# A change to a kernel

A Trainium2 kernel in Tile for eight cores. Each change is traced through the code before it is run; then its result is given, and at the end why.

## The inputs

From the reference program:

~~~python
kernel_name = 'mk_macaron_d1_jaxref_r8_110c62'
~~~

The reference program's inputs, by name, type and shape, before any split over the cores:

~~~text
L0_attn_hidden_states: bfloat16 [1, 2048, 128]
L0_attn_Wq: bfloat16 [128, 128]
L0_attn_Wk: bfloat16 [128, 128]
L0_attn_Wv: bfloat16 [128, 128]
L0_attn_Wg: bfloat16 [128, 128]
L0_attn_Wo: bfloat16 [128, 128]
L0_attn_sk_w1: bfloat16 [128, 16]
L0_attn_sk_w2: bfloat16 [16, 256]
L0_attn_sk_b2: bfloat16 [256]
L0_attn_sv_w1: bfloat16 [128, 16]
L0_attn_sv_w2: bfloat16 [16, 256]
L0_attn_sv_b2: bfloat16 [256]
L0_attn_gnorm_w: bfloat16 [32]
L0_ffn_shared_gate: bfloat16 [256, 128]
L0_ffn_shared_up: bfloat16 [256, 128]
L0_ffn_shared_down: bfloat16 [128, 256]
L0_ffn_gate_w: bfloat16 [8, 128, 256]
L0_ffn_up_w: bfloat16 [8, 128, 256]
L0_ffn_down_w: bfloat16 [8, 256, 128]
L0_ffn_router_w: bfloat16 [8, 128]
L0_ffn_routing_bias: bfloat16 [8]
~~~

## The kernel

This version passes the check below. Parts that the changes do not touch are left out, as marked.

~~~python
import ml_dtypes
import numpy as np
import concourse.bass as bass
from concourse import mybir
F32 = mybir.dt.float32
F32R = mybir.dt.float32r
BF16 = mybir.dt.bfloat16
F16 = mybir.dt.float16
ALU = mybir.AluOpType
ACT = mybir.ActivationFunctionType
AX = mybir.AxisListType
NCORES = 8
T = 256
D = 128
NE = 9
SH = 8
GROUPS = [list(range(8))]
EXP_LO = float(np.exp(-64.0))
KCOS, KSIN, QCOS, QSIN, B4, B2, ONES, TAB_N = 0, 64, 128, 384, 640, 644, 646, 774
BLK, B4T, CTAB_N = 0, 128, 256
def input_shard_spec():
    return {"L0_attn_hidden_states": (None, ("core_a", "core_b", "hbm"), None)}
def _table():
    half = 16
    inv = (1.0 / 10000.0 ** (np.arange(half, dtype=np.float32) / half)).astype(np.float32)
    tab = np.zeros((NCORES, 128, TAB_N), np.float32)
    p = np.arange(128)
    for r in range(NCORES):
        pos = (r * T + np.arange(T)).astype(np.float32)
        ang = (pos[:, None] * inv[None, :]).astype(np.float32)
        c = np.concatenate([np.cos(ang), np.cos(ang)], 1)
        s = np.concatenate([-np.sin(ang), np.sin(ang)], 1)
        for tt in range(2):
            tab[r, :, KCOS + tt * 32:KCOS + tt * 32 + 32] = c[tt * 128:tt * 128 + 128]
            tab[r, :, KSIN + tt * 32:KSIN + tt * 32 + 32] = s[tt * 128:tt * 128 + 128]
        scale = np.float32(32 ** -0.5)
        tab[r, :, QCOS:QCOS + T] = np.tile(c.T, (4, 1)) * scale
        tab[r, :, QSIN:QSIN + T] = np.tile(s.T, (4, 1)) * scale
        tab[r, :, B4:B4 + 4] = (p[:, None] // 32) == np.arange(4)[None, :]
        tab[r, :, B2:B2 + 2] = (p[:, None] // 64) == np.arange(2)[None, :]
        tab[r, :8, ONES:ONES + 128] = (np.arange(8) < r)[:, None]
    return tab
def _const():
    tab = np.zeros((128, CTAB_N), np.float32)
    p = np.arange(128)
    tab[:, BLK:BLK + 128] = ((p[:, None] // 32) == (p[None, :] // 32)) / 32.0
    tab[:4, B4T:B4T + 128] = np.arange(4)[:, None] == (p[None, :] // 32)
    return tab
def _prefix():
    pre = np.zeros((NCORES, 8, 16, 6, 128), np.float32)
    for r in range(NCORES):
        for p in range(16):
            for g in range(2):
                for h in range(4):
                    pre[r, :r, p, g, 32 * h + 16 * g + p] = 1.0
            for g in range(4):
                for j in range(2):
                    pre[r, :r, p, 2 + g, 64 * j + 16 * g + p] = 1.0
    return pre.reshape(NCORES, 128, 768)
def _select():
    sel = np.zeros((16, 8, 128), np.float32)
    for k in range(16):
        sel[k, k % 8] = 0.5
    return sel.astype(ml_dtypes.bfloat16)
def kernel(tc, ins, outs):
    nc = tc.nc
    f = {k[3:]: v for k, v in ins.items()}
    out = outs[0]
    x_d = f["attn_hidden_states"]
    last = {}
    with (
        tc.sbuf_pool(name="const", bufs=1) as cp,
        tc.sbuf_pool(name="work", bufs=2) as wp,
        tc.psum_pool(name="pm", bufs=1) as pm,
        tc.psum_pool(name="pacc", bufs=1) as pacc,
    ):
        def single(shape, dt, name):
            return cp.tile(shape, dt, name=name)
        turn = [0]
        def bank(name, shape=(128, 512), dt=F32, slot=None):
            if slot is None:
                slot, turn[0] = turn[0], (turn[0] + 1) % 7
            if slot == "acc":
                return pacc.tile(list(shape), dt, name=name, tag="acc")
            return pm.tile(list(shape), dt, name=name, tag=f"mm{slot}")
        def mm(o, l, r, start=True, stop=True, **kw):
            return nc.tensor.matmul(o, lhsT=l, rhs=r, start=start, stop=stop, skip_group_check=True, **kw)
        E = mybir.EngineType
        by_hand = {E.PE, E.DVE, E.Activation, E.Pool}
# ... lines 90 to 101 left out
        rb_bf = single([1, 8], BF16, "rb_bf")
        nc.sync.dma_start(rb_bf[:], f["ffn_routing_bias"][:].unsqueeze(0))
        sg_bf = single([128, 2, D], BF16, "sg_bf")
        su_bf = single([128, 2, D], BF16, "su_bf")
# ... lines 106 to 113 left out
        down = single([128, NE, 2, D], F32R, "down")
        ident = single([128, 128], F32, "ident")
        nhalf = single([128, 2], F32, "nhalf")
        nc.gpsimd.memset(ident[:], 0.0)
        nc.gpsimd.affine_select(out=ident[:], in_=ident[:], compare_op=ALU.not_equal, fill=1.0,
                                            base=0, pattern=[[-1, 128]], channel_multiplier=1)
        nc.gpsimd.memset(nhalf[:], -0.5)
        nc.gpsimd.dma_start(gate[:, 4:8], f["ffn_gate_w"][4:8].rearrange(gu))
        busy_w = single([128, 512], BF16, "busy_w")
        nc.vector.memset(busy_w[:], 0.0)
        def busy(n, slot=None):
            if n == 0:
                return
            ps = bank("busy", slot=slot)
            for _ in range(n):
                mm(ps[:], busy_w[:, 0:128], busy_w[:])
        def fill(n, slot):
            if n == 0:
                return
            ps = bank("fill", (128, 128), slot=slot)
            for _ in range(n):
                mm(ps[:], busy_w[:, 0:128], busy_w[:, 0:128])
# ... lines 136 to 144 left out
        ones_m = single([128, 128], F32R, "ones_m")
        nc.vector.tensor_scalar(ones_m[:], ones[:], 1.0 / 128, None, ALU.mult)
        eps_row = single([1, T], F32R, "eps_row")
        for i in range(2):
            nc.vector.tensor_scalar(eps_row[:, i * 128:i * 128 + 128], ones[0:1, :], 128e-5, None, ALU.mult)
        nones_m = single([128, 128], F32R, "nones_m")
        nc.vector.tensor_scalar(nones_m[:], ones[:], -1.0 / 128, None, ALU.mult)
        xT0 = wp.tile([128, T], F32R, name="xT0", tag="xr", bufs=1)
        x320 = wp.tile([128, T], F32, name="x320", tag="x32", bufs=1)
        mv = single([128, 2, 2], F32, "mv")
        sts = [wp.tile([128, 6], F32, name=f"st{a}", tag="st") for a in range(2)]
# ... lines 156 to 159 left out
        rs = single([128, 2], F32, "rs")
        nc.vector.tensor_scalar(rs[:], mv[:, :, 1], 1e-5, None, ALU.add)
        nc.gpsimd.tensor_tensor(rs[:], rs[:], nhalf[:], op=ALU.pow)
        nc.gpsimd.dma_start(up[:, 0:4], f["ffn_up_w"][0:4].rearrange(gu))
# ... lines 164 to 167 left out
        cmat = single([128, 128], F32R, "cmat")
        nc.gpsimd.tensor_scalar(cmat[:], ident[:], -1.0 / 128, None, ALU.add)
        nc.vector.tensor_copy(ident_bf[:], ident[:])
        nc.vector.tensor_copy(ident_h[:], ident[:])
        rw32 = single([8, D], F32, "rw32")
        nc.vector.tensor_copy(rw32[:], rw_bf[:])
        for e in range(4):
            nc.scalar.copy(gate[:, e], gate_bf[:, e])
        halves = [slice(0, 128), slice(128, 256)]
        rwT = single([128, 8], F32, "rwT")
        prw = bank("prw")
        nc.tensor.transpose(prw[:, 0:8], rw32[:], ident[0:8, 0:8])
        xn = single([128, 2, D], F32, "xn")
        pts = []
        for a in range(2):
            nc.vector.tensor_scalar(xn[:, a], x_bf[:, a], mv[:, a, 0:1], rs[:, a:a + 1], ALU.subtract, ALU.mult)
            pts.append(bank(f"pt{a}", (128, 128)))
            nc.tensor.transpose(pts[a][:], xn[:, a], ident[:])
        nc.vector.tensor_copy(rwT[:], prw[:, 0:8])
        nc.scalar.copy(x320[:, halves[0]], pts[0][:])
        nc.vector.tensor_copy(x320[:, halves[1]], pts[1][:])
        psh = []
        for i, src in enumerate((sg_bf, su_bf)):
            psh.append(bank(f"psh{i}", (128, 2, 128), BF16))
            for c in range(2):
                nc.tensor.transpose(psh[i][:, c], src[:, c], ident_bf[:])
        nc.scalar.copy(gate[:, SH].rearrange("h (p c) -> h c p", c=2), psh[0][:])
        nc.vector.tensor_copy(xT0[:, halves[0]], pts[0][:])
        nc.scalar.copy(xT0[:, halves[1]], pts[1][:])
        nc.scalar.activation(up[:, SH].rearrange("h (p c) -> h c p", c=2), psh[1][:], ACT.Copy, scale=0.5)
        x0T = single([128, T], BF16, "x0T")
        def early_pe():
            ps = bank("psd", (128, 4, 128), BF16, slot="acc")
            for c in range(2):
                nc.tensor.transpose(ps[:, c], sd_bf[:].rearrange("h (p c) -> h c p", c=2)[:, c], ident_bf[:])
            for a in range(2):
                nc.tensor.transpose(ps[:, 2 + a], x_bf[:, a], ident_bf[:])
            return ps
        def early_copy(ps):
            nc.scalar.copy(down[:, SH], ps[:, 0:2])
            nc.scalar.copy(x0T[:], ps[:, 2:4].rearrange("p a t -> p (a t)"))
        def ffn(xT, x32, res, tag, late):
            at = {"lg": 1, "g8": 3, "g0": 4, "u8": 5, "g1": 6, "g2": 0, "g3": 2, "u0": 1, "pwT": 3, "g4": 4, "wb0": 6, "wb1": 5, "wb2": 2,
# ... lines 211 to 214 left out
            for a in range(2):
                mm(lg[:, a * 8:a * 8 + 8], x32[:, halves[a]], rwT[:], start=False)
            sgs = {}
            hhs = {}
            xws = {SH: xT, 0: xT}
            gs = {}
            def gates(e, act=True):
                g = gs[e] = bank(f"g{tag}{e}", slot=at[f"g{e}"])
                for c in range(2):
                    mm(g[:, c * 256:c * 256 + 256], gate[:, e].rearrange("h (p c) -> h c p", c=2)[:, c], xT[:], start=(c == 0))
                if act:
                    silu(e)
            def silu(e):
                sgs[e] = wp.tile([128, 512], F32, name=f"sg{tag}{e}", tag="sg", bufs=NE)
                last["act"] = nc.scalar.activation(sgs[e][:], gs[e][:], ACT.Silu).ins
            def ups(e, split=False):
                u = bank(f"u{tag}{e}", slot=at[f"u{e}"])
                for c in range(2):
                    mm(u[:, c * 256:c * 256 + 256], up[:, e].rearrange("h (p c) -> h c p", c=2)[:, c], xws[e][:], start=(c == 0))
                hhs[e] = wp.tile([128, 2, T], F32R, name=f"h{tag}{e}", tag="h", bufs=6)
                if split:
                    for c in range(2):
                        nc.vector.tensor_tensor(hhs[e][:, c], sgs[e][:, c * 256:c * 256 + 256], u[:, c * 256:c * 256 + 256], op=ALU.mult)
                else:
                    nc.vector.tensor_tensor(hhs[e][:].rearrange("p c t -> p (c t)"), sgs[e][:], u[:], op=ALU.mult)
            def downs(e, last_e=False):
                for c in range(2):
                    mm(acc[:], down[:, e, c], hhs[e][:, c], start=False, stop=(last_e and c == 1))
            p = wp.tile([128, 2, 8], F32, name="p" + tag, tag="rp")
            top = wp.tile([128, 2, 8], F32, name="top" + tag, tag="rtop")
            wm = wp.tile([128, 2, 8], F32, name="wm" + tag, tag="rwm")
            sm = wp.tile([128, 2], F32, name="sm" + tag, tag="rsm")
            w = wp.tile([128, 2, 8], F32, name="w" + tag, tag="rw")
            w16 = wp.tile([128, 2, 16], BF16, name="w16" + tag, tag="rw16")
            wT = wp.tile([16, T], BF16, name="wT" + tag, tag="wT")
# ... lines 250 to 257 left out
            nc.vector.reciprocal(sm[:], sm[:])
            rc = sm[:].unsqueeze(2).to_broadcast([128, 2, 8])
            nc.vector.tensor_tensor(w16[:, :, 0:8], wm[:], rc, op=ALU.mult)
            nc.vector.tensor_tensor(w[:], wm[:], rc, op=ALU.mult)
# ... lines 262 to 267 left out
            early_copy(early_pe())
            silu(2)
            silu(3)
            pwT = bank("pwT" + tag, (16, T), BF16, slot=at["pwT"])
            wbs = {}
            def wb(pair):
                b = bank(f"wb{tag}{pair}", (128, 2, 256), slot=at[f"wb{pair}"])
                for j in range(2):
                    mm(b[:, j], sel[:, 2 * pair + j], wT[:], start=(j == 0))
                wbs[2 * pair], wbs[2 * pair + 1] = b[:, 0], b[:, 1]
                return b
            def wb_copy(pair, b):
                t = wp.tile([128, 2, 256], F32, name=f"wbs{tag}{pair}", tag="wbs", bufs=3)
                nc.scalar.copy(t[:], b[:])
                wbs[2 * pair], wbs[2 * pair + 1] = t[:, 0], t[:, 1]
            def xw(e, eng):
                t = wp.tile([128, T], F32R, name=f"xw{tag}{e}", tag="xw", bufs=8)
                last[e] = eng.tensor_tensor(t[:], xT[:].bitcast(F32), wbs[e], op=ALU.mult).ins
                xws[e] = t
            for a in range(2):
                nc.tensor.transpose(pwT[:, halves[a]], w16[:, a], ident_bf[:])
            nc.vector.tensor_copy(wT[:], pwT[:])
            ups(0)
# ... lines 291 to 296 left out
            wb_copy(2, wb(2))
            silu(5)
            ups(1)
            ups(2)
# ... lines 301 to 304 left out
            acc = pacc.tile([128, T], F32, name="acc" + tag, tag="acc")
# ... lines 306 to 337 left out
        nc.sync.dma_start(w2_bf[:, 1], f["attn_sv_w2"][:, :])
        nc.sync.dma_start(b2[0:1, 0], f["attn_sk_b2"][:].unsqueeze(0))
        nc.sync.dma_start(b2[0:1, 1], f["attn_sv_b2"][:].unsqueeze(0))
        wo_bf = single([128, D], BF16, "wo_bf")
        nc.sync.dma_start(wo_bf[:], f["attn_Wo"][:, :])
        gn_bf = single([128, 1], BF16, "gn_bf")
        for h in range(4):
            nc.sync.dma_start(gn_bf[32 * h:32 * h + 32, :], f["attn_gnorm_w"][:].unsqueeze(1))
        tab = single([128, TAB_N], F32, "tab")
        nc.sync.dma_start(tab[:], nc.inline_tensor(_table(), name="tabd")[bass.ds(spid, 1)].rearrange("o p c -> p (o c)"))
        pre32 = single([128, 6, 128], F32, "pre32")
        nc.sync.dma_start(pre32[:].rearrange("p g c -> p (g c)"),
                          nc.inline_tensor(_prefix(), name="pred")[bass.ds(spid, 1)].rearrange("o p c -> p (o c)"))
        ctab = single([128, CTAB_N], F32, "ctab")
        nc.sync.dma_start(ctab[:], nc.inline_tensor(_const(), name="ctabd")[:, :])
        up_bf = single([128, NE, 256], BF16, "up_bf")
# ... lines 354 to 364 left out
        def prep():
            pw1 = bank("pw1", (16, 2, 128), BF16, slot=2)
            for i in range(2):
                nc.tensor.transpose(pw1[:, i], w1_bf[:, i], ident_bf[:])
            nc.scalar.preload_act_table_set("natural_log_exp_and_others")
            nc.scalar.copy(w1T[:], pw1[:])
        def slot_bias(i, a, slot):
            if i == 0:
                psl0.append(bank(f"psl0{a}", (128, 256), slot=slot))
                o = psl0[a][:]
            else:
                if a == 0:
                    psl1.append(bank("psl1", (128, 2, 256), slot=slot))
                o = psl1[0][:, a]
            mm(o, ones_bf[0:2, :], b2[:, i], start=(i == 0 or a == 0), stop=False)
        psl0, psl1 = [], []
        def prep0():
            pw12 = bank("pw12", (128, 2, 256), slot=4)
            for i in range(2):
                mm(pw12[:, i], w1T[:, i], w2_bf[:, i], start=(i == 0))
            nc.vector.tensor_copy(w12[:], pw12[:])
            fill(1, 1)
        def prep1():
            slot_bias(0, 0, 0)
        def prep2():
            slot_bias(0, 1, 4)
            fill(6, 1)
            slot_bias(1, 0, 1)
            slot_bias(1, 1, 1)
# ... lines 394 to 400 left out
        nc.gpsimd.tensor_copy(gn[:], gn_bf[:])
        nc.gpsimd.tensor_tensor(wog[:], wo_bf[:], gn[:].to_broadcast([128, 128]), op=ALU.mult)
        tri = single([128, 128], F32, "tri")
        nc.gpsimd.memset(tri[:], 1.0)
# ... lines 405 to 410 left out
        mone = single([8, 128], F32R, "mone")
        nc.gpsimd.tensor_copy(mone[:], tab[0:8, ONES:ONES + 128])
        neg = single([128, 2, 128], BF16, "neg")
        nc.gpsimd.memset(neg[:], 0.0)
        nc.gpsimd.affine_select(out=neg[:], in_=neg[:], compare_op=ALU.is_ge, fill=-1e30,
                                base=0, pattern=[[0, 2], [1, 128]], channel_multiplier=-1)
        ctab_r = single([128, CTAB_N], F32R, "ctab_r")
        nc.gpsimd.tensor_copy(ctab_r[:], ctab[:])
        Hvf = [single([128, 2, 4, 32], F32R, f"Hvf{a}") for a in range(2)]
        zero = single([128, 256], F32, "zero")
# ... lines 421 to 425 left out
        nc.gpsimd.tensor_copy(down_bf[:, SH], down[:, SH].bitcast(F32))
        ident_r = single([128, 128], F32R, "ident_r")
        nc.gpsimd.tensor_copy(ident_r[:], ident[:])
        sel_h = single([8, 8, 128], F16, "sel_h")
        nc.gpsimd.tensor_copy(sel_h[:], sel[0:8])
        def layernorm(acc, hooks):
            ar = wp.tile([128, T], F32R, name="ar1", tag="ar", bufs=1)
            for a in range(2):
                nc.scalar.copy(ar[:, halves[a]], acc[:, halves[a]])
            hooks[0]()
            pc = [bank(f"pc{a}", (128, 128), slot=(5, 6)[a]) for a in range(2)]
            for a in range(2):
                mm(pc[a][:], cmat[:], ar[:, halves[a]])
            pvar = [bank(f"pvar1{a}", (128, 128), slot=(2, 3)[a]) for a in range(2)]
            for a in range(2):
                mm(pvar[a][:], ones_m[0:1, :], eps_row[:, halves[a]], stop=False)
            hooks[1]()
            sq = [wp.tile([128, 128], F32R, name=f"lsq1{a}", tag="lsq") for a in range(2)]
            rs = [wp.tile([128, 128], F32, name=f"rs1{a}", tag="rs") for a in range(2)]
# ... lines 445 to 453 left out
            for a in range(2):
                nc.vector.tensor_tensor(xr[:, halves[a]], pc[a][:], rs[a][:], op=ALU.mult)
            y = single([128, T], F32, "y1")
            nc.vector.tensor_copy(y[:], acc[:])
            return y, xr
        y1T, xaT = layernorm(acc1, (prep0, prep1, prep2))
        xa = [xaT[:, halves[a]] for a in range(2)]
        wkv = [single([128, 2, 256], BF16, f"wkv{i}") for i in range(2)]
        ex = [single([128, 2, 256], F32, f"ex{i}") for i in range(2)]
        kr = single([128, 2, D], F16, "kr")
        v = single([128, 2, D], F16, "v")
        t1 = single([128, 2, 4, 32], F32, "t1")
        t2 = single([128, 2, 4, 32], F32, "t2")
        tq = single([128, 2, T], F32, "tq")
        qT = single([128, T], F16, "qT")
        qTr = single([128, T], F32R, "qTr")
        kT = single([128, T], F16, "kT")
        gc = single([128, T], F32, "gc")
        sgt = single([128, T], F32, "sgt")
        stk = single([128, 64], F32R, "stk")
        stv = single([128, 64], F32R, "stv")
        zrow = [single([1, 256], F32R, f"zrow{i}") for i in range(2)]
        st0 = single([128, 128], F32, "st0")
        ST = single([128, 4, 2, 128], F16, "ST")
        rz = [single([128, 2, 256], F32, f"rz{i}") for i in range(2)]
        every_k = single([128, 4, 2, 64], F32R, "every_k")
        every_v = single([128, 2, 4, 64], F32R, "every_v")
        zall = [single([8, 256], F32R, f"zall{i}") for i in range(2)]
        b4 = tab[:, B4:B4 + 4].unsqueeze(2).to_broadcast([128, 4, 64])
        b2m = tab[:, B2:B2 + 2].unsqueeze(2).to_broadcast([128, 2, 32])
        Hk = [single([128, 4, 64], F32R, f"Hk{a}") for a in range(2)]
        Hk0 = single([128, 4, 64], F32, "Hk0s")
        Hv0 = single([128, 2, 2, 32], F32, "Hv0s")
        lgt = [single([128, 4, 64], F32, f"lgt{a}") for a in range(2)]
        pp = [single([128, 4, 64], BF16, f"pp{a}") for a in range(2)]
        mx = single([128, 2, 4], F32, "mx")
        sm = single([128, 2, 4], F32, "sm")
        epsm = single([128, 2, 4], F32, "epsm")
        epsT = single([4, T], F32R, "epsT")
        ppT = [single([128, 2, 128], BF16, f"ppT{a}") for a in range(2)]
        ppTr = [single([128, 2, 128], F32R, f"ppTr{a}") for a in range(2)]
        wvT = single([128, 2, T], BF16, "wvT")
        def key_states(dst, tiles):
            for h in range(4):
                for a in tiles:
                    mm(dst[32 * h:32 * h + 32, :], kr[:, a, 32 * h:32 * h + 32], wkv[0][:, a, 64 * h:64 * h + 64],
                       start=(a == 0), stop=(a == tiles[-1]), tile_position=(0, 32 * h))
        def value_states(dst, tiles):
            for h in range(4):
                c, j = divmod(h, 2)
                for a in tiles:
                    mm(dst[64 * j:64 * j + 64, 32 * c:32 + 32 * c], wkv[1][:, a, 64 * h:64 * h + 64], v[:, a, 32 * h:32 * h + 32],
                       start=(a == 0), stop=(a == tiles[-1]), tile_position=(0, 64 * j))
        def z_row(i):
            p = bank(f"pzr{i}", (1, 256), slot=6)
            for a in range(2):
                mm(p[:], ones_bf[:, 0:1], wkv[i][:, a], start=(a == 0), stop=(a == 1))
            nc.scalar.copy(zrow[i][:], p[:])
        def z_local(i, slot):
            p = bank(f"pz{i}", (128, 2, 256), slot=slot)
            mm(p[:, 0], tri_bf[:], wkv[i][:, 0], start=True, stop=False)
            mm(p[:, 1], ones_bf[:], wkv[i][:, 0], start=False, stop=False)
            mm(p[:, 1], tri_bf[:], wkv[i][:, 1], start=False, stop=False)
            return p
        def z_inverse(p, i, a):
            nc.scalar.activation(rz[i][:, a], p[:, a], ACT.Ln)
            nc.scalar.activation(rz[i][:, a], rz[i][:, a], ACT.Exp, scale=-1.0)
        def slots(i, a, src):
            nc.scalar.activation(ex[i][:, a], src, ACT.Relu, scale=-1.0)
        def slots_exp(i, a):
            nc.scalar.activation(wkv[i][:, a], ex[i][:, a], ACT.Exp, scale=-1.0)
        def floor(i, a):
            nc.vector.tensor_scalar(wkv[i][:, a], wkv[i][:, a], EXP_LO, 2.0 ** 46, ALU.max, ALU.mult)
        def attention(cc):
# ... lines 528 to 544 left out
            slots(1, slice(0, 2), psl1[0][:])
            kcos = tab[:, KCOS:KCOS + 64].rearrange("p (a d) -> p a d", a=2).unsqueeze(2)
            ksin = tab[:, KSIN:KSIN + 64].rearrange("p (a d) -> p a d", a=2).unsqueeze(2)
            src = pkv[:, :, 0].rearrange("p a (g d) -> p a g d", d=32)
            nc.vector.tensor_tensor(t1[:], src, kcos.to_broadcast([128, 2, 4, 32]), op=ALU.mult)
            nc.vector.tensor_tensor(t2[:, :, :, 0:16], src[:, :, :, 16:32], ksin[:, :, :, 0:16].to_broadcast([128, 2, 4, 16]), op=ALU.mult)
            nc.vector.tensor_tensor(t2[:, :, :, 16:32], src[:, :, :, 0:16], ksin[:, :, :, 16:32].to_broadcast([128, 2, 4, 16]), op=ALU.mult)
            floor(0, 0)
            floor(0, 1)
            nc.vector.tensor_tensor(kr[:].rearrange("p a d -> p (a d)"), t1[:].rearrange("p a g d -> p (a g d)"),
                                    t2[:].rearrange("p a g d -> p (a g d)"), op=ALU.add)
            def q_rope(i):
                nc.vector.tensor_tensor(tq[:, i], pq[:, i], tab[:, QCOS + i * T:QCOS + i * T + T], op=ALU.mult)
            q_rope(0)
            slots_exp(1, slice(0, 2))
# ... lines 560 to 564 left out
            z_row(0)
            nc.scalar.copy(v[:], pkv[:, :, 1])
            nk = cc.remote_dma_broadcast_einops(every_k[:].rearrange("p h g m -> p (h g) m"), stk[:], remote_sem=rk,
                                                repeat=pat, sizes={"p": 16})
            n0 = cc.remote_dma_broadcast_einops(zall[0][:], zrow[0][:], remote_sem=rz0, repeat="R p f -> S (R p) f")
            pkT = bank("pkT", (128, T), F16, slot=0)
            for a in range(2):
                nc.tensor.transpose(pkT[:, halves[a]], kr[:, a], ident_h[:])
            nc.scalar.copy(kT[:], pkT[:])
            floor(1, slice(0, 2))
            nc.vector.tensor_tensor(qT[:], tq[:, 0], tq[:, 1], op=ALU.add)
            nc.scalar.copy(st0[:, 0:64], pstk[:, 1])
            nc.gpsimd.tensor_tensor(Hk0[:], st0[:, 0:64].unsqueeze(1).to_broadcast([128, 4, 64]), b4, op=ALU.mult)
            nc.scalar.copy(gc[:], pg[:])
            pz0 = z_local(0, 1)
            fill(7, "acc")
            for h in range(4):
                hs = slice(32 * h, 32 * h + 32)
                ps = bank(f"S{h}", (128, 2, 128), slot=(2, 5, 4, 0)[h])
                for a in range(2):
                    mm(ps[:, a], kT[hs, halves[a]], qT[hs, halves[a]], start=(a == 0))
                if h < 3:
                    nc.vector.tensor_tensor(ST[:, h], ps[:], tri[:].unsqueeze(1).to_broadcast([128, 2, 128]), op=ALU.mult)
            cc.wait_inc(rz0, n0, acquire=[zall[0][:]])
            cc.wait_inc(rk, nk, acquire=[every_k[:]])
# ... lines 590 to 595 left out
            for g in range(2):
                mm(pk[:], pre_r[:, g], every_k[:, :, g], start=(g == 0), stop=(g == 1))
            nc.vector.tensor_tensor(ST[:, 3], ps[:], tri[:].unsqueeze(1).to_broadcast([128, 2, 128]), op=ALU.mult)
            nc.vector.tensor_tensor(Hk[0][:], pk[:], b4, op=ALU.mult)
            for a in range(2):
# ... lines 601 to 613 left out
            pz1 = z_local(1, 5)
            mm(pn[0][:], qTr[:, halves[0]], Hk[0][:].rearrange("p h m -> p (h m)"), start=False)
            mm(pn[1][:], qTr[:, halves[1]], Hk[1][:].rearrange("p h m -> p (h m)"), start=False)
            for a in range(2):
                mm(pz1[:, a], mone[:], zall[1][:], start=False)
            nc.scalar.copy(st0[:, 64:128], pstv[:, 1])
            nc.gpsimd.tensor_scalar(sgt[:], gc[:], -80.0, None, ALU.max)
            for c in range(2):
                nc.gpsimd.tensor_tensor(Hv0[:, c], st0[:, 64 + 32 * c:96 + 32 * c].unsqueeze(1).to_broadcast([128, 2, 32]), b2m, op=ALU.mult)
            cc.wait_inc(rv, nv, acquire=[every_v[:]])
            acc2 = [bank("acc20", (128, 128), slot="acc")]
            mm(acc2[0][:], ident[:], y1T[:, halves[0]], stop=False)
            pv = bank("pv", (128, 2, 2, 32), slot=2)
            for g in range(4):
                mm(pv[:].rearrange("p j c d -> p (j c d)"), pre_r[:, 2 + g], every_v[:, :, g], start=(g == 0), stop=(g == 3))
            pwv = bank("pwv", (128, 2, T), BF16, slot=6)
            for c in range(2):
                for a in range(2):
                    nc.tensor.transpose(pwv[:, c, halves[a]], wkv[1][:, a, c * 128:c * 128 + 128], ident_bf[:])
            def scaled(a):
                nc.vector.tensor_tensor(lgt[a][:].rearrange("p h m -> p (h m)"), pn[a][:], rz[0][:, a], op=ALU.mult)
            def row_max(a):
                nc.vector.tensor_reduce(mx[:, a], lgt[a][:], axis=AX.X, op=ALU.max)
            def centred(a):
                nc.vector.tensor_tensor(lgt[a][:], lgt[a][:], mx[:, a].unsqueeze(2).to_broadcast([128, 4, 64]), op=ALU.subtract)
            def exps(a):
                nc.scalar.activation(lgt[a][:], lgt[a][:], ACT.Exp)
            def row_sum(a):
                nc.vector.tensor_reduce(sm[:, a], lgt[a][:], axis=AX.X, op=ALU.add)
            def row_sum_sq():
                nc.vector.scalar_tensor_tensor(epsm[:], sm[:], 1e-5, sm[:], ALU.mult, ALU.mult)
            pe_t = []
            def row_sum_t():
                pe = bank("pe", (4, T), slot=5)
                pe_t.append(pe)
                for a in range(2):
                    nc.tensor.transpose(pe[:, halves[a]], epsm[:, a], ident[:])
            ppt = []
            def probs(a):
                nc.vector.tensor_tensor(pp[a][:].rearrange("p h m -> p (h m)"), lgt[a][:].rearrange("p h m -> p (h m)"), rz[1][:, a], op=ALU.mult)
                ppt.append(bank(f"ppt{a}", (128, 2, 128), BF16, slot=(1, 5)[a]))
                for c in range(2):
                    nc.tensor.transpose(ppt[a][:, c], pp[a][:, 2 * c:2 * c + 2].rearrange("p h m -> p (h m)"), ident_bf[:])
            def probs_t(a):
                nc.vector.tensor_copy(ppT[a][:], ppt[a][:])
                nc.gpsimd.tensor_copy(ppTr[a][:], ppT[a][:])
            spare = bank("spare", (128, 128), slot=3)
            def refill(n, t):
                for _ in range(n):
                    mm(t[:], busy_w[:, 0:128], busy_w[:, 0:128])
            scaled(0)
            z_inverse(pz1, 1, 0)
            scaled(1)
            z_inverse(pz1, 1, 1)
            row_max(0)
            row_max(1)
            centred(0)
            exps(0)
            centred(1)
            exps(1)
            nc.scalar.copy(wvT[:], pwv[:])
            refill(12, spare)
            for c in range(2):
                nc.vector.tensor_tensor(Hvf[0][:, c, 2 * c:2 * c + 2], pv[:].rearrange("p j c d -> p c j d")[:, c], b2m, op=ALU.mult)
                nc.gpsimd.tensor_tensor(Hvf[1][:, c, 2 * c:2 * c + 2], Hvf[0][:, c, 2 * c:2 * c + 2].bitcast(F32), Hv0[:, c], op=ALU.add)
            probs(0)
# ... lines 680 to 687 left out
            ps, AT, po = {}, {}, {}
            def weights_neg(a):
                for j in range(2):
                    ps[a, j] = bank(f"A{a}{j}", (128, 2, 128), slot=((0, 4), (1, 6))[a][j])
                    AT[a, j] = wp.tile([128, 2, 128], F16, name=f"AT{a}{j}", tag=f"AT{j}")
                mm(ps[a, 1][:], ident_bf[:], neg[:], stop=False)
            def weights_mm(a):
                for j in (1, 0):
                    for c in range(2):
                        ms = slice(64 * j, 64 * j + 64)
                        mm(ps[a, j][:, c], wvT[ms, c, halves[a]], ppT[a][ms, c], start=(j == 0 and c == 0))
            def weights_mask(a):
                nc.scalar.activation(AT[a, 1][:], ps[a, 1][:], ACT.Relu)
                nc.vector.tensor_tensor(AT[a, 0][:], ps[a, 0][:], tri[:].unsqueeze(1).to_broadcast([128, 2, 128]), op=ALU.mult)
            def value_pass(a):
                po[a] = bank(f"po{a}", (128, 128), slot=(2, 0)[a])
                for c in range(2):
                    mm(po[a][:], Hvf[a][:, c].rearrange("p g d -> p (g d)"), ppTr[a][:, c], start=(c == 0), stop=False)
                for j in (1, 0):
                    for c in range(2):
                        h = 2 * c + j
                        mm(po[a][32 * h:32 * h + 32, :], v[:, a, 32 * h:32 * h + 32], AT[a, j][:, c], start=False, tile_position=(0, 32 * h))
            pss, og, sq, rr, oT = {}, {}, {}, {}, {}
            def square(a):
                sq[a] = wp.tile([128, 128], F32R, name=f"sq{a}", tag="sq")
                nc.scalar.activation(sq[a][:], po[a][:], ACT.Square)
            def gated(a):
                og[a] = wp.tile([128, 128], F32, name=f"og{a}", tag="og")
                nc.vector.tensor_tensor(og[a][:], po[a][:], sgt[:, halves[a]], op=ALU.mult)
            def mean_square(a):
                pss[a] = bank(f"pss{a}", (128, 128), slot=(4, 6)[a])
                mm(pss[a][:], ctab_r[0:4, B4T:B4T + 128], epsT[:, halves[a]], stop=False)
                mm(pss[a][:], ctab_r[:, BLK:BLK + 128], sq[a][:], start=False)
            def norm(a, step):
                if step == 0:
                    rr[a] = wp.tile([128, 128], F32, name=f"rr{a}", tag="rr")
                    nc.scalar.activation(rr[a][:], pss[a][:], ACT.Ln)
                elif step == 1:
                    nc.scalar.activation(rr[a][:], rr[a][:], ACT.Exp, scale=-0.5)
                else:
                    oT[a] = wp.tile([128, 128], F32R, name=f"oT{a}", tag="oT")
                    nc.vector.tensor_tensor(oT[a][:], og[a][:], rr[a][:], op=ALU.mult)
            pvar, lsq, rs = {}, {}, {}
            def centre(a):
                mm(acc2[a][:], nones_m[:], ar2[:, halves[a]], start=False)
                pvar[a] = bank(f"pvar2{a}", (128, 128), slot=(5, 6)[a])
                mm(pvar[a][:], ones_m[0:1, :], eps_row[:, halves[a]], stop=False)
            def squares(a):
                lsq[a] = wp.tile([128, 128], F32R, name=f"lsq2{a}", tag="lsq")
                nc.scalar.activation(lsq[a][:], acc2[a][:], ACT.Square)
            def variance(a):
                mm(pvar[a][:], ones_m[:], lsq[a][:], start=False)
            def inverse(a, step):
                if step == 0:
                    rs[a] = wp.tile([128, 128], F32, name=f"rs2{a}", tag="rs")
                    nc.scalar.activation(rs[a][:], pvar[a][:], ACT.Ln)
                else:
                    nc.scalar.activation(rs[a][:], rs[a][:], ACT.Exp, scale=-0.5)
            def normal(dst, a):
                nc.vector.tensor_tensor(dst[:, halves[a]], acc2[a][:], rs[a][:], op=ALU.mult)
            weights_neg(0)
            refill(4, spare)
            weights_mm(0)
            weights_neg(1)
            weights_mm(1)
            row_sum(1)
            row_sum_sq()
            row_sum_t()
            weights_mask(0)
            weights_mask(1)
            nc.scalar.copy(epsT[:], pe_t[0][:])
            value_pass(0)
            value_pass(1)
            square(0)
            gated(0)
            square(1)
            gated(1)
            mean_square(0)
            mean_square(1)
            acc2.append(bank("acc21", (128, 128), slot=1))
            mm(acc2[1][:], ident[:], y1T[:, halves[1]], stop=False)
            norm(0, 0)
            norm(1, 0)
            norm(0, 1)
            norm(1, 1)
            norm(0, 2)
            norm(1, 2)
            refill(12, spare)
            mm(acc2[0][:], wog[:], oT[0][:], start=False)
            mm(acc2[1][:], wog[:], oT[1][:], start=False)
            refill(4, spare)
            nc.scalar.copy(ar2[:, halves[0]], acc2[0][:])
            nc.scalar.copy(ar2[:, halves[1]], acc2[1][:])
            centre(0)
            centre(1)
            refill(4, spare)
            squares(0)
            squares(1)
            variance(0)
            variance(1)
            inverse(0, 0)
            inverse(1, 0)
            inverse(0, 1)
            inverse(1, 1)
            lg2.append(bank("lgf2", slot=0))
            for a in range(2):
                mm(lg2[0][:, a * 8:a * 8 + 8], ones_bf[0:1, :], rb_bf[:], start=(a == 0), stop=False)
            for a in range(2):
                acc3.append(bank(f"accf2{a}", (128, D), slot=(2, 4)[a]))
                mm(acc3[a][:], tokens(ar2[:], a), ident_r[:], stop=False)
            refill(11, spare)
            for a in range(2):
                normal(x322, a)
                mm(lg2[0][:, a * 8:a * 8 + 8], x322[:, halves[a]], rwT[:], start=False)
            for a in range(2):
                normal(xT2, a)
        def tokens(t, a):
            return t.rearrange("p (t a) -> p a t", a=2)[:, a]
        ar2 = single([128, T], F32R, "ar2")
        x322 = single([128, T], F32, "x322")
        xT2 = single([128, T], F16, "xT2")
        lg2 = []
        acc3 = []
        with tc.collective(replica_groups=GROUPS, shared_outs=[every_k[:], every_v[:], zall[0][:], zall[1][:]], sems=4) as cc:
            attention(cc)
        def ffn2(x16, lg, acc):
            at = {"g8": 5, "u8": "acc", "g0": 1, "u0": 6, "g1": 3, "u1": 0, "pwT": 5, "g2": 1, "g3": "acc", "wb1": 5, "wb2": 6, "wb0": 3,
                  "u2": 1, "u3": 5, "g4": "acc", "wb3": 6, "g5": 3, "u4": 0, "u5": 1, "g6": "acc", "u6": 5, "g7": 6, "u7": 3}
            gs, us, sgs, hhs, wbs, xws = {}, {}, {}, {}, {}, {}
            def gates(e):
                gs[e] = bank(f"gf2{e}", slot=at[f"g{e}"])
                for c in range(2):
                    mm(gs[e][:, c * 256:c * 256 + 256], gate_bf[:, e].rearrange("h (p c) -> h c p", c=2)[:, c], x16[:], start=(c == 0))
            def silu(e):
                sgs[e] = wp.tile([128, 512], BF16, name=f"sgf2{e}", tag="sg", bufs=NE)
                last["act"] = nc.scalar.activation(sgs[e][:], gs[e][:], ACT.Silu).ins
            def ups(e, x):
                us[e] = bank(f"uf2{e}", slot=at[f"u{e}"])
                for c in range(2):
                    mm(us[e][:, c * 256:c * 256 + 256], up_bf[:, e].rearrange("h (p c) -> h c p", c=2)[:, c], x[:], start=(c == 0))
            def hidden(e, split=False):
                hhs[e] = wp.tile([128, 2, T], BF16, name=f"hf2{e}", tag="h", bufs=6)
                views = [t.rearrange("p (c t) -> p c t", c=2) for t in (sgs[e][:], us[e][:])]
                views.append(hhs[e][:])
                for a in (range(2) if split else range(1)):
                    g, u, h = [t.rearrange("p c (t a) -> p a c t", a=2)[:, a] if split else t for t in views]
                    nc.vector.tensor_tensor(h, g, u, op=ALU.mult)
            def weigh(e):
                nc.vector.tensor_tensor(hhs[e][:], hhs[e][:], wbs[e].unsqueeze(1).to_broadcast([128, 2, T]), op=ALU.mult)
            def downs(e, last_e=False):
                for a in range(2):
                    for c in range(2):
                        mm(acc[a][:], tokens(hhs[e][:, c], a), down_bf[:, e, c], start=False, stop=(last_e and c == 1))
            def wb(pair):
                b = bank(f"wbf2{pair}", (128, 2, 256), slot=at[f"wb{pair}"])
                for j in range(2):
                    mm(b[:, j], sel_h[:, 2 * pair + j], wT[:], start=(j == 0))
                wbs[2 * pair], wbs[2 * pair + 1] = b[:, 0], b[:, 1]
                return b
            def wb_copy(pair, b):
                t = wp.tile([128, 2, 256], F16, name=f"wbsf2{pair}", tag="wbs", bufs=3)
                nc.scalar.copy(t[:], b[:])
                wbs[2 * pair], wbs[2 * pair + 1] = t[:, 0], t[:, 1]
            def xw(e, eng):
                xws[e] = wp.tile([128, T], F16, name=f"xwf2{e}", tag="xw", bufs=8)
                eng.tensor_tensor(xws[e][:], x16[:], wbs[e], op=ALU.mult)
            p = wp.tile([128, 2, 8], F32, name="pf2", tag="rp")
            top = wp.tile([128, 2, 8], F32, name="topf2", tag="rtop")
            wm = wp.tile([128, 2, 8], F32, name="wmf2", tag="rwm")
            sm2 = wp.tile([128, 2], F32, name="smf2", tag="rsm")
            w16 = single([128, 2, 8], F16, "w16f2")
            wT = single([8, T], F16, "wTf2")
            for a in range(2):
                nc.vector.max(top[:, a], lg[:, a * 8:a * 8 + 8])
            nc.scalar.activation(p[:], lg[:, 0:16], ACT.Tanh, scale=0.5)
            gates(SH)
            silu(SH)
            ups(SH, x16)
            nc.vector.tensor_scalar(p[:], p[:], 1.0, 1e-30, ALU.add, ALU.max)
            for a in range(2):
                nc.vector.scalar_tensor_tensor(wm[:, a], lg[:, a * 8:a * 8 + 8], top[:, a, 1:2], p[:, a], ALU.is_ge, ALU.mult,
                                               accum_out=sm2[:, a:a + 1])
            nc.vector.reciprocal(sm2[:], sm2[:])
            nc.vector.tensor_tensor(w16[:], wm[:], sm2[:].unsqueeze(2).to_broadcast([128, 2, 8]), op=ALU.mult)
            gates(0)
            ups(0, x16)
            silu(0)
            gates(1)
            ups(1, x16)
            hidden(SH)
            pwT = bank("pwTf2", (8, T), F16, slot=at["pwT"])
            for a in range(2):
                nc.tensor.transpose(pwT[:, halves[a]], w16[:, a], ident_h[:])
            nc.scalar.copy(wT[:], pwT[:])
            silu(1)
            gates(2)
            silu(2)
            gates(3)
            hidden(0)
            wb(1)
            silu(3)
            wb_copy(2, wb(2))
            wb_copy(0, wb(0))
            xw(2, nc.vector)
            xw(3, nc.vector)
            hidden(1)
            downs(SH)
            ups(2, xws[2])
            ups(3, xws[3])
            hidden(2)
            hidden(3)
            weigh(0)
            weigh(1)
            gates(4)
            silu(4)
            wb_copy(3, wb(3))
            gates(5)
            silu(5)
            for e in (4, 5, 6, 7):
                xw(e, nc.gpsimd)
            ups(4, xws[4])
            hidden(4)
            gates(6)
            silu(6)
            ups(5, xws[5])
            hidden(5)
            downs(2)
            gates(7)
            silu(7)
            downs(3)
            ups(6, xws[6])
# ... lines 919 to 926 left out
        nc.scalar.preload_act_table_set("silu_and_others")
        ffn2(xT2, lg2[0], acc3)
        res = [single([128, D], BF16, f"res{a}") for a in range(2)]
        alls = single([128, 8, 2, D], BF16, "alls")
        with tc.collective(replica_groups=GROUPS, shared_outs=[alls[:]], sems=1) as cc:
            (recv2,) = cc.sems
            n = 0
            for a in range(2):
                nc.scalar.copy(res[a][:], acc3[a][:])
                n += cc.remote_dma_broadcast_einops(alls[:, :, a], res[a][:], remote_sem=recv2, repeat="R p f -> S p R f")
            cc.wait_inc(recv2, n, acquire=[alls[:]])
        main.__exit__(None, None, None)
        nc.sync.dma_start(out[0].rearrange("(r p a) d -> p r (a d)", r=8, p=128), alls[:].rearrange("p r a d -> p r (a d)"))
~~~

## The check

Each version is built for the chip and then run in the instruction-level simulator with its race detector on. The run must end, and the outputs must be finite and agree with the reference within bounds. A version can fail by a data race, a semaphore race, a deadlock, NaN or inf, wrong values, a read of memory that it has not written, or a refusal by the build. The simulator fills memory that was never written with NaN and refuses most reads of bytes that still belong to an earlier tile. Tile gives a tile its slot at its first write; tiles of one tag take their slots in the order in which the code first writes them, while other ready work may be reordered; a deadlock over slots is found when the kernel is built.

## Change 1, to the kernel above

~~~diff
--- before.py
+++ after.py
@@ -17,7 +17,7 @@
 GROUPS = [list(range(8))]
 EXP_LO = float(np.exp(-64.0))
 KCOS, KSIN, QCOS, QSIN, B4, B2, ONES, TAB_N = 0, 64, 128, 384, 640, 644, 646, 774
-BLK, B4T, CTAB_N = 0, 128, 256
+BLK, CTAB_N = 0, 128
 def input_shard_spec():
     return {"L0_attn_hidden_states": (None, ("core_a", "core_b", "hbm"), None)}
 def _table():
@@ -44,7 +44,6 @@
     tab = np.zeros((128, CTAB_N), np.float32)
     p = np.arange(128)
     tab[:, BLK:BLK + 128] = ((p[:, None] // 32) == (p[None, :] // 32)) / 32.0
-    tab[:4, B4T:B4T + 128] = np.arange(4)[:, None] == (p[None, :] // 32)
     return tab
 def _prefix():
     pre = np.zeros((NCORES, 8, 16, 6, 128), np.float32)
@@ -488,8 +487,7 @@
         pp = [single([128, 4, 64], BF16, f"pp{a}") for a in range(2)]
         mx = single([128, 2, 4], F32, "mx")
         sm = single([128, 2, 4], F32, "sm")
-        epsm = single([128, 2, 4], F32, "epsm")
-        epsT = single([4, T], F32R, "epsT")
+        epsm = single([128, 2, 4], F32R, "epsm")
         ppT = [single([128, 2, 128], BF16, f"ppT{a}") for a in range(2)]
         ppTr = [single([128, 2, 128], F32R, f"ppTr{a}") for a in range(2)]
         wvT = single([128, 2, T], BF16, "wvT")
@@ -642,12 +640,6 @@
                 nc.vector.tensor_reduce(sm[:, a], lgt[a][:], axis=AX.X, op=ALU.add)
             def row_sum_sq():
                 nc.vector.scalar_tensor_tensor(epsm[:], sm[:], 1e-5, sm[:], ALU.mult, ALU.mult)
-            pe_t = []
-            def row_sum_t():
-                pe = bank("pe", (4, T), slot=5)
-                pe_t.append(pe)
-                for a in range(2):
-                    nc.tensor.transpose(pe[:, halves[a]], epsm[:, a], ident[:])
             ppt = []
             def probs(a):
                 nc.vector.tensor_tensor(pp[a][:].rearrange("p h m -> p (h m)"), lgt[a][:].rearrange("p h m -> p (h m)"), rz[1][:, a], op=ALU.mult)
@@ -714,9 +706,10 @@
             def gated(a):
                 og[a] = wp.tile([128, 128], F32, name=f"og{a}", tag="og")
                 nc.vector.tensor_tensor(og[a][:], po[a][:], sgt[:, halves[a]], op=ALU.mult)
+            def mean_eps(a):
+                pss[a] = bank(f"pss{a}", (128, 128), slot=(4, 6)[a])
+                mm(pss[a][:], epsm[:, a].unsqueeze(2).to_broadcast([128, 4, 32]), ident_r[:], stop=False)
             def mean_square(a):
-                pss[a] = bank(f"pss{a}", (128, 128), slot=(4, 6)[a])
-                mm(pss[a][:], ctab_r[0:4, B4T:B4T + 128], epsT[:, halves[a]], stop=False)
                 mm(pss[a][:], ctab_r[:, BLK:BLK + 128], sq[a][:], start=False)
             def norm(a, step):
                 if step == 0:
@@ -752,11 +745,11 @@
             weights_mm(1)
             row_sum(1)
             row_sum_sq()
-            row_sum_t()
             weights_mask(0)
             weights_mask(1)
-            nc.scalar.copy(epsT[:], pe_t[0][:])
             value_pass(0)
+            mean_eps(0)
+            mean_eps(1)
             value_pass(1)
             square(0)
             gated(0)
@@ -772,7 +765,7 @@
             norm(1, 1)
             norm(0, 2)
             norm(1, 2)
-            refill(12, spare)
+            refill(9, spare)
             mm(acc2[0][:], wog[:], oT[0][:], start=False)
             mm(acc2[1][:], wog[:], oT[1][:], start=False)
             refill(4, spare)
@@ -780,7 +773,7 @@
             nc.scalar.copy(ar2[:, halves[1]], acc2[1][:])
             centre(0)
             centre(1)
-            refill(4, spare)
+            refill(1, spare)
             squares(0)
             squares(1)
             variance(0)
@@ -795,12 +788,12 @@
             for a in range(2):
                 acc3.append(bank(f"accf2{a}", (128, D), slot=(2, 4)[a]))
                 mm(acc3[a][:], tokens(ar2[:], a), ident_r[:], stop=False)
-            refill(11, spare)
+            refill(7, spare)
             for a in range(2):
                 normal(x322, a)
                 mm(lg2[0][:, a * 8:a * 8 + 8], x322[:, halves[a]], rwT[:], start=False)
-            for a in range(2):
-                normal(xT2, a)
+            normal(xT2, 0)
+            nc.gpsimd.tensor_copy(xT2[:, halves[1]], x322[:, halves[1]])
         def tokens(t, a):
             return t.rearrange("p (t a) -> p a t", a=2)[:, a]
         ar2 = single([128, T], F32R, "ar2")
@@ -878,8 +871,8 @@
             pwT = bank("pwTf2", (8, T), F16, slot=at["pwT"])
             for a in range(2):
                 nc.tensor.transpose(pwT[:, halves[a]], w16[:, a], ident_h[:])
+            silu(1)
             nc.scalar.copy(wT[:], pwT[:])
-            silu(1)
             gates(2)
             silu(2)
             gates(3)
~~~

### Trace

1. The hunks in order:
- Constants: `CTAB_N` goes 256 to 128 and `B4T` goes away; `_const` loses its row block; `ctab` and `ctab_r` become [128,128].
- `epsm` becomes F32R, still [128,2,4]; `epsT` goes.
- `row_sum_t` and `pe` (tag mm5) go, with the ScalarE copy into `epsT`.
- New `mean_eps(a)` opens `pss[a]` (mm4, mm6) with a matmul of `epsm` against `ident_r`; `mean_square` keeps only its second matmul.
- Both `mean_eps` calls come between `value_pass(0)` and `value_pass(1)`.
- `refill` counts fall: 12 to 9, 4 to 1, 11 to 7, all on `spare` (mm3).
- `xT2[:, 128:256]` now comes from a GpSimd copy of `x322`.
- In `ffn2`, `silu(1)` precedes the `wT` copy.

2. Are the removed names and columns still used? `B4T` was read in `_const` and in the old `mean_square`, both gone. `epsT` and `pe_t` were read in printed lines that are gone too. The remaining use, `ctab_r[:, BLK:BLK + 128]`, spans columns 0 to 127, all of the 128. The DMA `ctab[:]` from `[:, :]` and the copy to `ctab_r` take full shapes of equal size. Lines 680 to 687 and some others are left out, so a further use there cannot be checked.

3. Does the new matmul give the same numbers? A matmul is lhsT.T @ rhs. The stationary operand has L[k, 32h+i] = epsm[k,a,h], as `unsqueeze(2).to_broadcast([128, 4, 32])` repeats each of four values 32 times. With rhs the identity, out[m,n] = epsm[n,a,m//32]. The old form was sum over h of (h == m//32) * epsT[h,n], with epsT[h,n] = epsm[n,a,h]. At m=0, h=0; at m=70, h=2; at m=127, h=3: the two agree throughout. Rounding to F32R happened in `epsT` before and happens in `epsm` now, so the values match to that rounding.

4. Is the operand legal? Both sides are F32R in SBUF, K=128, M=128, N=128; the output of 512 bytes per partition lies in one 2 KiB bank. The stationary pattern is partition dim, then [1,4] and [0,32]. The Trainium skill gives an operand one start address and step/count pairs, with partitions from dim 0 alone; the zero step stays in dim 2. Strided F32R stationary operands occur already, as in `gate[:, e].rearrange("h (p c) -> h c p", c=2)[:, c]`. A two-free-dim stationary with a zero step is new here: other stationaries are flattened first. The skill does not say that a zero step is refused, nor that it is accepted; a remaining doubt for the builder stays open. `ident_r` is written by `nc.gpsimd.tensor_copy(ident_r[:], ident[:])` before attention.

5. Who writes `epsm`, and may it be F32R? `row_sum_sq()` writes all [128,2,4] on VectorE from `sm`, without an accumulator output, so no low-precision accumulation arises. F32R outputs of VectorE exist elsewhere (`ones_m`, `hhs`). `row_sum(1)` fills `sm[:,1]` in a printed line; `row_sum(0)` must be in the left-out lines, which the diff does not touch. `row_sum_sq` comes before `mean_eps` in program order, so Tile gives the matmul a wait on it.

6. Do the banks become free in time? First trip: mm4 held `A01` (`((0, 4), (1, 6))[0][1]`), whose one reader is the Relu in `weights_mask(0)`. Second: mm6 held `A11`, read by the Relu in `weights_mask(1)`. Both masks are issued before `mean_eps`, and neither needs anything issued after it. TensorE therefore pauses at worst for ScalarE. `value_pass(1)` next takes mm0, held by `A00`, read by the VectorE multiply of `weights_mask(0)`. ScalarE's `square(0)` needs only `po[0]`, already issued. No circle of waits forms.

7. Does the accumulation group survive the interruption? `mean_eps(0)` uses `start=True` on bank mm4 and sets the bits on all four quadrants × 128 columns. The `value_pass(1)` matmuls between write mm0, whose zero region is a different bank. `mean_square(0)` then has `start=False` and adds. For a=1, bank mm6 is likewise untouched in between. The Ln in `norm(a, 0)` follows `mean_square`, and is ordered by the write to `pss[a]`; reading the eps part alone is excluded by that dependency.

8. What did the removed `pe` order? It sat on mm5 between `ppt1` and `pvar20`. Now `pvar20` follows `ppt1` directly. `ppt1` feeds `ppT[1]` through `probs_t(1)` (its call is not printed), and `weights_mm(1)` reads `ppT[1]`, long before `centre(0)`. Tile releases by all accessors, so the slot wait moves to that reader.

9. The refill counts only change how many throwaway products land in `spare`, each with start=True, and nothing reads it. mm3 is next claimed by `gf21`, after the last refill. All counts stay above zero.

10. `xT2`, half 1: `normal(x322, 1)` writes x322[:,128:256] as acc2*rs in F32; the GpSimd copy rounds it to F16. The old code computed the same product into F16 directly, so values agree up to the same rounding. Source and destination are SBUF, so GpSimd's lack of PSUM access is no matter. Readers `gates(SH)` and `ups(SH, x16)` take both halves, and Tile tracks both writers, VectorE for 0 and GpSimd for 1. Does Pool meet a cross-core hazard? Each core copies its own partitions, and x322's writer is VectorE, waited on by semaphore. The later Pool `xw` needs `wbs`, far behind.

11. The swap in `ffn2`: `silu(1)` needs only `gs[1]` (mm3), made by `gates(1)`, issued before `pwT`. `wT` needs `pwT` on mm5, which waits for `silu(SH)` on `g8`. Neither needs the other. Tag "sg" is still written in the order SH, 0, 1, 2, with 9 slots. `wb0` on mm3 comes after `silu(1)` in either order.

12. Weighing: no race, stale read or wrong value follows from the printed lines. The riskiest new access is the broadcast stationary read of `epsm`; its data is closed by `row_sum_sq()` before `mean_eps(0)`, and its banks by `weights_mask(0)` and `weights_mask(1)`. What remains is a build refusal of the zero-step operand, for which nothing printed speaks. The forecast is that the version passes.

Verdict before the run: it passes the check (chance of passing: 86 in 100).

### Result

The version was refused by the build.

~~~text
AssertionError: matmul: the stationary operand (lhsT) lowers to [[8, 128], [1, 4], [0, 32]], which must be a [K, M] pattern with exactly one free dimension (got 3 dims including the partition dim); slice or rearrange lhsT so its free dims merge (the compiler back end: "RHS AP can only have one free dimension")
~~~

## Trying a fix

Step 4 of the trace left this doubt open. The pattern [[8, 128], [1, 4], [0, 32]] is `epsm[:, a].unsqueeze(2).to_broadcast([128, 4, 32])` in `mean_eps`: row step 8 over 128 partitions, then two free dims, steps 1 and 0, which cannot merge. The 32 copies have to lie in SBUF, so `row_sum_sq` should write them.

~~~diff
--- before.py
+++ after.py
@@ -488,5 +488,5 @@
         mx = single([128, 2, 4], F32, "mx")
         sm = single([128, 2, 4], F32, "sm")
-        epsm = single([128, 2, 4], F32R, "epsm")
+        epsm = single([128, 8, 32], F32R, "epsm")
         ppT = [single([128, 2, 128], BF16, f"ppT{a}") for a in range(2)]
         ppTr = [single([128, 2, 128], F32R, f"ppTr{a}") for a in range(2)]
@@ -640,5 +640,6 @@
                 nc.vector.tensor_reduce(sm[:, a], lgt[a][:], axis=AX.X, op=ALU.add)
             def row_sum_sq():
-                nc.vector.scalar_tensor_tensor(epsm[:], sm[:], 1e-5, sm[:], ALU.mult, ALU.mult)
+                sums = sm[:].rearrange("p a h -> p (a h)").unsqueeze(2).to_broadcast([128, 8, 32])
+                nc.vector.scalar_tensor_tensor(epsm[:], sums, 1e-5, sums, ALU.mult, ALU.mult)
             ppt = []
             def probs(a):
@@ -709,5 +710,5 @@
             def mean_eps(a):
                 pss[a] = bank(f"pss{a}", (128, 128), slot=(4, 6)[a])
-                mm(pss[a][:], epsm[:, a].unsqueeze(2).to_broadcast([128, 4, 32]), ident_r[:], stop=False)
+                mm(pss[a][:], epsm[:, 4 * a:4 * a + 4].rearrange("p h d -> p (h d)"), ident_r[:], stop=False)
             def mean_square(a):
                 mm(pss[a][:], ctab_r[:, BLK:BLK + 128], sq[a][:], start=False)
~~~

The stationary slice now merges to 128 adjacent F32R elements, with column 32h+i holding the value of head h, so the product is the intended one. `epsm` grows from 32 to 1024 bytes per partition, less than the 2048 freed by `epsT`, `ctab` and `ctab_r`. The new risk is the zero-step input of `scalar_tensor_tensor`; two free dims, and broadcasts in `tensor_tensor` elsewhere, speak for it. A second fault hidden by the build stop is possible but unlikely. Chance of passing: 87 in 100.

The patched version passed the check.

The run confirms that one merged free dimension builds and that the whole passes in the simulator; it was not run on a chip. The fault is cured with no order added. It costs 256 elements per partition written on VectorE instead of 8. "The 32 copies have to lie in SBUF" is too strong: the version before the change held one value per head and took the repetition from the constant table. A split per head, as in `key_states`, would also leave one free dimension, but with a zero step. No run tested any other hunk alone.

## Why change 1 failed

The deciding rule comes from the build's message: a stationary operand, DoubleRow `perf_mode` aside, is the partition dimension and exactly one free dimension. Before the change, the opening product took `ctab_r[0:4, B4T:B4T + 128]` as its stationary operand, one contiguous run; the constant table held the repetition over each head's columns, and `epsT` was the moving operand.

The trace in hindsight. Step 4 went wrong. It noted that "a two-free-dim stationary with a zero step is new here: other stationaries are flattened first", then left the doubt open, and step 12 weighed it as something "for which nothing printed speaks". The doubt was also aimed at the zero step, while the message objects to the number of free dimensions.

The printed code pointed there: the stationary slice `Hvf[a][:, c]` is rearranged to `p (g d)` before its product, and the one-free-dim stationaries `gate[...][:, c]` and `tokens(hhs[e][:, c], a)` are strided but single. The page statement on step/count pairs gives the general operand form and was taken to cover the stationary one. Step 4's precedent, the `gate` slice, proved only that a stride is allowed.

Step 12's "no race, stale read or wrong value" could not be tested while the build was refused; the patched version's pass bears it out in the simulator, with `epsm` laid out differently.

To carry over. When a change broadcasts, slices or rearranges a matmul's stationary operand, write its pattern as [step, count] pairs and merge them by hand: without a DoubleRow `perf_mode`, it must end as the partition dimension and one free dimension.
